# A change to a kernel

A Trainium2 kernel in raw Bass. Each change is traced through the code before it is run; then its result is given, and at the end why.

## The inputs

From the reference program:

~~~python
kernel_name = 'mk_adaln_d1_jaxref_r4_04c994'
~~~

The reference program's inputs, by name, type and shape:

~~~text
L0_attn_hidden_states: float32 [4, 512, 512]
L0_attn_Wq: float32 [512, 384]
L0_attn_Wk: float32 [512, 384]
L0_attn_Wv: float32 [512, 768]
L0_attn_Wa: float32 [512, 6]
L0_attn_Wb: float32 [512, 6]
L0_attn_Wg: float32 [512, 768]
L0_attn_Wo: float32 [768, 512]
L0_attn_conv_wq: float32 [384, 4]
L0_attn_conv_wk: float32 [384, 4]
L0_attn_conv_wv: float32 [768, 4]
L0_attn_A_log: float32 [6]
L0_attn_dt_bias: float32 [6]
L0_attn_norm_weight: float32 [128]
L0_ffn_w_gate: float32 [2048, 512]
L0_ffn_w_up: float32 [2048, 512]
L0_ffn_w_down: float32 [512, 2048]
L0_c: float32 [4, 512]
L0_wmod: float32 [512, 3072]
~~~

## The kernel

This version passes the check below. Parts that the changes do not touch are left out, as marked.

~~~python
import numpy as np
import concourse.bass as bass
from concourse import mybir
NB, SEQ, D, H, DK, DV, FF = 4, 512, 512, 6, 64, 128, 2048
NS = SEQ // 128
HEADS = [0, 2, 4, 1, 3, 5]
EPS = 1e-5
NT1 = 19
CONSTS = ["ident", "SG", "LE", "CH0", "CH1", "BO", "ON", "EP", "LL"]
def constants():
    i = np.arange(128)
    r, c = i[:, None], i[None, :]
    same = (r // 64) == (c // 64)
    m = {
        "ident": r == c,
        "SG": (r > c) & same,
        "LE": (r <= c) & same,
        "CH0": (r < 64) & (c >= 0),
        "CH1": (r >= 64) & (c >= 0),
        "BO": same,
        "ON": np.full((128, 128), 1.0 / 128),
        "EP": np.full((128, 128), EPS * DK),
        "LL": same & (r % 64 >= 32) & (c % 64 < 32),
    }
    cols = [m[n].astype(np.float32) for n in CONSTS]
    sel = np.zeros((128, NB * 128), np.float32)
    for b in range(NB):
        sel[b, b * 128:(b + 1) * 128] = 1.0
    extra = np.zeros((128, 8), np.float32)
    extra[:, 0] = EPS
    extra[:, 1] = 1.0
    return np.ascontiguousarray(np.concatenate(cols + [sel, extra], axis=1))
class Eng:
    def __init__(self, sem):
        self.sem, self.n, self.q, self.seen = sem, 0, [], {}
    def wait(self, *toks):
        for t in toks:
            if t is None:
                continue
            if isinstance(t, (list, tuple)) and t and isinstance(t[0], (list, tuple)):
                self.wait(*t)
                continue
            if not t:
                continue
            sem, v = t
            if self.seen.get(id(sem), 0) < v:
                self.seen[id(sem)] = v
                self.q.append(lambda e, sem=sem, v=v: e.wait_ge(sem, v))
    def op(self, fn, *waits, inc=True):
        self.wait(*waits)
        if not inc:
            self.q.append(fn)
            return None
        self.n += 1
        self.q.append(lambda e: fn(e).then_inc(self.sem, 1))
        return (self.sem, self.n)
    def run(self, e):
        for f in self.q:
            f(e)
class Slot:
    def __init__(self, sem):
        self.sem, self.n = sem, 0
    def start(self, eng, out, in_, *waits):
        eng.wait(*waits)
        self.n += 16
        eng.q.append(lambda e: e.dma_start(out, in_).then_inc(self.sem, 16))
        return (self.sem, self.n)
class Ring:
    def __init__(self, n):
        self.n, self.i, self.free = n, -1, [[] for _ in range(n)]
    def take(self):
        self.i = (self.i + 1) % self.n
        return self.i, self.free[self.i]
def build(nc, x, W1, cw, dtb, alog, nw, Wo, cT, wmod, wg, cst, out):
    f32, f32r = mybir.dt.float32, mybir.dt.float32r
    ALU, ACT = mybir.AluOpType, mybir.ActivationFunctionType
    names = [0]
    def at(off, shape, dt=f32):
        names[0] += 1
        n = 4
        for s in shape[1:]:
            n *= s
        assert off % 32 == 0 and off + n <= 229216, (off, n)
        return nc.alloc_sbuf_tensor_at(f"t{names[0]}", shape, dt, offset=off)
    class Map:
        def __init__(self, base):
            self.p = base
        def new(self, shape, dt=f32):
            n = 4
            for s in shape[1:]:
                n *= s
            t = at(self.p, shape, dt)
            self.p += (n + 31) // 32 * 32
            return t
    scrU = nc.dram_tensor("scrU", (16, 128, 15, 128), f32).ap()
    scrA = nc.dram_tensor("scrA", (NS, 96, 32, 32), f32).ap()
    scrP = nc.dram_tensor("scrP", (NS, 96, 32, 32), f32).ap()
    scrX = nc.dram_tensor("scrX", (16, 128, D), f32).ap()
    M = Map(16384)
    NC_ = len(CONSTS) * 128
    cs = M.new([128, NC_ + 512 + 8])
    C = {n: cs[:, i * 128:(i + 1) * 128] for i, n in enumerate(CONSTS)}
    sel = cs[0:4, NC_:NC_ + 512]
    epsc, onec = cs[:, NC_ + 512:NC_ + 513], cs[:, NC_ + 513:NC_ + 514]
    ident = C["ident"]
# ... lines 106 to 111 left out
    EX = M.new([128, NS, 4, 24])
    GC = M.new([128, NS, 2, NB, 3])
    mv, rs = M.new([128, 16, 2]), M.new([128, 16])
    st6 = M.new([128, 2, 6])
    kT = M.new([128, 3, NB * SEQ])
    P = M.new([128, NS, 24, 128])
    top = M.p
    A_ = Map(top)
# ... lines 120 to 123 left out
    Wlo = [A_.new([128, 4, 128], f32r) for _ in range(2)]
    Y = [A_.new([128, SEQ]) for _ in range(2)]
    O = [A_.new([128, SEQ]) for _ in range(3)]
    Am = A_.new([128, 24, 128])
    GMT = A_.new([128, H, 128])
    EV = A_.new([128, H, 128])
    Ab = [A_.new([128, H, 128]) for _ in range(2)]
    nAp, Pp, tmp = A_.new([96, 32, 32]), A_.new([96, 32, 32]), A_.new([96, 256])
    assert A_.p <= 229216, A_.p
    p_off = top - NS * 24 * 128 * 4
    S_ = Map(p_off)
    wm = [S_.new([128, 4, 512]) for _ in range(2)]
    modn = S_.new([4, 6, 512])
    X = [S_.new([128, D]) for _ in range(3)]
    XN = [S_.new([128, D]) for _ in range(2)]
    HF = [S_.new([128, 4, 128]) for _ in range(2)]
# ... lines 140 to 142 left out
    w_off = a_after_h + 11 * 2048 + 24 * 512
    Wearly = [at(w_off + i * 2048, [128, 4, 128], f32r) for i in range(4)]
    WH, WL = Whi + Wearly[0:2], Wlo + Wearly[2:4]
# ... lines 146 to 150 left out
    B_ = Map(top)
    S = B_.new([128, NB * 3, 128])
    Sg = B_.new([128, 3, 128])
    U = [B_.new([128, 15, 128]) for _ in range(2)]
# ... lines 155 to 161 left out
    XB = [B_.new([128, D]) for _ in range(2)]
    YB = [B_.new([128, D]) for _ in range(2)]
# ... lines 164 to 169 left out
    XC = [c0.new([128, D]) for _ in range(2)]
    XNC = [c0.new([128, D]) for _ in range(2)]
    hfc_off = c0.p
    HFC = [c0.new([128, 4, 128]) for _ in range(2)]
    XC += [at(hfc_off + i * 2048, [128, D]) for i in range(2)]
    SI = [c0.new([128, 512]) for _ in range(2)]
    XF = [at(c0.p + i * 2048, [128, D]) for i in range(4)]
    FH = [c0.new([128, 512], f32r) for _ in range(4)]
    FL = [c0.new([128, 512], f32r) for _ in range(4)]
    assert c0.p <= top, (c0.p, top)
    GF = at(a_after_h, [128, 512])
    C_ = Map(229216 - 9 * 6144)
# ... lines 182 to 187 left out
    PSt = nc.alloc_psum_tensor("ps", [128, 8, 512], f32)
    def bank(i):
        return PSt[:, i, :]
    def pair(i):
        return PSt[:, 2 * i:2 * i + 2, 0:384].rearrange("p a (m t) -> p a m t", m=3)
    def heads(t):
        return t.rearrange("p (a m) t -> p a m t", a=2)
    nsem = [0]
    def sem():
        nsem[0] += 1
        return nc.alloc_semaphore(f"s{nsem[0]}")
    PE, V, SC, G, SY = (Eng(sem()) for _ in range(5))
    def slots(n):
        return [Slot(sem()) for _ in range(n)]
    def bc(ap, axis, shape):
        return ap.unsqueeze(axis).broadcast_to(shape)
    def mm(o, l, r, start, stop, last=False, *waits):
        return PE.op(lambda e: e.matmul(o, l, r, start=start, stop=stop, skip_group_check=True), *waits, inc=last)
    def mm3(o, lh, ll, rh, rl, first, stop, last=False):
        mm(o, lh, rh, first, False)
        mm(o, ll, rh, False, False)
        return mm(o, lh, rl, False, stop, last)
    def tr(o, i, idn, last=False, *waits):
        return PE.op(lambda e: e.transpose(o, i, idn), *waits, inc=last)
    def act(o, i, f, *waits, **k):
        return SC.op(lambda e: e.activation(o, i, f, **k), *waits)
    def tt(E, o, a, b, op, *waits):
        return E.op(lambda e: e.tensor_tensor(o, a, b, op), *waits)
    def ts(E, o, a, s1, s2, o1, o2, *waits):
        if s2 is None:
            return E.op(lambda e: e.tensor_scalar(o, a, s1, None, o1), *waits)
        return E.op(lambda e: e.tensor_scalar(o, a, s1, s2, o1, o2), *waits)
    def stt(o, a, s, b, o1, o2, *waits):
        return V.op(lambda e: e.scalar_tensor_tensor(o, a, s, b, o1, o2), *waits)
    def cp(E, o, i, *waits):
        return E.op(lambda e: e.tensor_copy(o, i), *waits)
# ... lines 224 to 227 left out
    def load_x(u):
        s, b = u // 4, u % 4
        r, free = x_ring.take()
        return r, x_slots[r].start(SY, X[r][:, :], x[b, s * 128:(s + 1) * 128, :], free)
    order = [s * 4 + b for b in range(4) for s in range(4)]
    xl = [load_x(order[0]), load_x(order[1])]
    t_id = k_id.start(SY, cs[:, 0:128], cst[:, 0:128])
# ... lines 235 to 239 left out
    def load_mod(i):
        r, free = wm_ring.take()
        t_wm.append((r, wm_slots[r].start(SY, wm[r][:, :, :], wmod[:, :, i * 512:(i + 1) * 512], free)))
    load_mod(0)
    load_mod(1)
    t_cst = Slot(sem()).start(SY, cs[:, 128:NC_ + 512], cst[:, 128:NC_ + 512])
# ... lines 246 to 251 left out
    WSEQ = [0, 1, 2, 3] + [4 + n for n in tiles]
# ... lines 253 to 255 left out
    def load_w(j):
        r, free = w_ring.take()
        return r, w_slots[r].start(SY, Wraw[r][:, :, :], W1[WSEQ[j]], free)
# ... lines 259 to 262 left out
    bfree = [[] for _ in range(8)]
    def split_w(j, ld):
        r, t = ld
        h, free = wh_ring.take()
        a = act(WH[h][:, :, :], Wraw[r][:, :, :], ACT.Copy, t, free)
        b = tt(V, WL[h][:, :, :], Wraw[r][:, :, :], WH[h][:, :, :].bitcast(f32), ALU.subtract, a, free)
        w_ring.free[r] = [b]
        return h, b
    def mod_rows(i):
        r, t = t_wm[i]
        bk = 6 + i % 2
        PE.wait(t, t_silu, bfree[bk])
        for k in range(4):
            tk = mm(bank(bk)[0:4, :], cTt[:, k, :], wm[r][:, k, :], k == 0, k == 3, k == 3)
        wm_ring.free[r] = [tk]
        if i in (1, 4):
            tm = ts(V, modn[:, i, :], bank(bk)[0:4, :], 1.0, None, ALU.add, None, tk)
        else:
            tm = cp(V, modn[:, i, :], bank(bk)[0:4, :], tk)
        bfree[bk] = [tm]
        return tm
    def mod_cols(i, dst, tm):
        PE.wait(tm, t_id, bfree[6])
        for k in range(4):
            tk = tr(bank(6)[:, k * 4:k * 4 + 4], modn[:, i, k * 128:(k + 1) * 128], ident[0:4, 0:4], k == 3)
        t = cp(V, modT[:, dst, :, :].rearrange("p k b -> p (k b)"), bank(6)[:, 0:16], tk)
        bfree[6] = [t]
        return t
    hf_free = [[], []]
    xn_free = [[], []]
    st_free = [[], []]
    def rstd(u, src, t_src):
        n = u % 2
        a = V.op(lambda e: e.bn_stats(st6[:, n, :], src), t_src, st_free[n])
        a = V.op(lambda e: e.bn_aggr(mv[:, u, :], st6[:, n, :]), a)
        st_free[n] = [a]
        l = act(rs[:, u:u + 1], mv[:, u, 1:2], ACT.Ln, a, bias=epsc)
        return act(rs[:, u:u + 1], rs[:, u:u + 1], ACT.Exp, l, scale=-0.5)
    def norms(us, src, stats, XNs, HFs, i_sh, i_sc, t_mod, ring, base, res):
        N, st = len(us), {}
        for n in range(N + 3):
            if n >= 3:
                u, o = us[n - 3], st[n - 3]
                c = (u % 4) * SEQ + (u // 4) * 128
                lo = tt(G, Hlo[:, :, c:c + 128], HFs[o["m"]][:, :, :], Hhi[:, :, c:c + 128].bitcast(f32),
                        ALU.subtract, o["hi"])
                hf_free[o["m"]] = [lo]
                res[u] = lo
            if n >= 2 and n - 2 < N:
                u, o = us[n - 2], st[n - 2]
                b, m = u % 4, n % 2
                c = b * SEQ + (u // 4) * 128
                hs = []
                for k in range(4):
                    i_, o_ = bank(o["bk"])[:, k * 128:(k + 1) * 128], HFs[m][:, k, :]
                    s1, s2 = modT[:, i_sc, k, b:b + 1], modT[:, i_sh, k, b:b + 1]
                    if n % 2:
                        hs.append(ts(V, o_, i_, s1, s2, ALU.mult, ALU.add, o["tk"], t_mod, hf_free[m]))
                    else:
                        hs.append(act(o_, i_, ACT.Identity, o["tk"], t_mod, hf_free[m], scale=s1, bias=s2))
                ring.free[o["r"]] = [hs[3]]
                o["hi"] = act(Hhi[:, :, c:c + 128], HFs[m][:, :, :], ACT.Copy, hs[3])
                o["m"] = m
            if n >= 1 and n - 1 < N:
                u, o = us[n - 1], st[n - 1]
                m = n % 2
                t_xn = ts(V, XNs[m][:, :], o["x"], mv[:, u, 0:1], rs[:, u:u + 1], ALU.subtract, ALU.mult, o["l"],
                          xn_free[m])
                o["rd"].append(t_xn)
                o["r"], free = ring.take()
                o["bk"] = base + o["r"]
                PE.wait(t_xn, free, t_id)
                for k in range(4):
                    tk = tr(bank(o["bk"])[:, k * 128:(k + 1) * 128], XNs[m][:, k * 128:(k + 1) * 128], ident, k == 3)
                xn_free[m] = [tk]
                o["tk"] = tk
            if n < N:
                xt, t, rd = src(n)
                st[n] = {"x": xt, "l": rstd(us[n], xt, [t, t_ep]) if stats else t, "rd": rd}
            yield
    wl = [load_w(0), load_w(1)]
    def src_x(n):
        r, t = xl[n]
        rd = []
        x_ring.free[r] = rd
        return X[r][:, :], t, rd
    t_hn = {}
    n_ring = Ring(2)
    t_m = []
    def norm_x():
        for n, _ in enumerate(norms(order, src_x, True, XN, HF, 0, 1, t_m, n_ring, 4, t_hn)):
            if 3 <= n + 2 < 16:
                xl.append(load_x(order[n + 2]))
            yield
    nrm = norm_x()
    next(nrm)
    next(nrm)
    m0, m1 = mod_rows(0), mod_rows(1)
    t_m += [mod_cols(0, 0, m0), mod_cols(1, 1, m1)]
    for _ in range(5):
        next(nrm)
    load_mod(2)
    load_mod(3)
    def late_mods(early):
        tms = early + [mod_rows(4), mod_rows(5)]
        t_sb, t_cb = mod_cols(3, 2, tms[1]), mod_cols(4, 3, tms[2])
        for n, i in ((0, 2), (1, 5)):
            src = modn[:, i, :]
            a = stt(gnat[:, n, :], src, -1.0, src, ALU.mult, ALU.max, tms[i - 2])
            a = ts(V, gnat[:, n, :], gnat[:, n, :], 0.25, None, ALU.max, None, a)
            c_ = ts(V, sgn[:, n, :], src, 0.0, 2.0, ALU.is_ge, ALU.mult, a)
            c_ = ts(V, sgn[:, n, :], sgn[:, n, :], -1.0, None, ALU.add, None, c_)
            t = tt(V, gnat[:, n, :], gnat[:, n, :], sgn[:, n, :], ALU.mult, c_)
        return t_sb, t_cb, t
    pr = Ring(4)
    def project(h, tw, b):
        i, free = pr.take()
        PE.wait(free, tw, t_hn[12 + b])
        c = slice(b * SEQ, (b + 1) * SEQ)
        for k in range(4):
            t = mm3(bank(i), WH[h][:, k, :], WL[h][:, k, :], Hhi[:, k, c], Hlo[:, k, c], k == 0, k == 3, k == 3)
        return i, t
    y_ring, o_ring = Ring(2), Ring(3)
    o_slots = slots(3)
    def conv(i, t, j, dst=None):
        y, free = y_ring.take() if dst is None else (None, [])
        p, yy = bank(i), Y[y] if dst is None else dst
        w = lambda n: cwt[:, j, n:n + 1]
        a = act(yy[:, :], p, ACT.Copy, t, free, t_cw, scale=w(3))
        for n in (2, 1, 0):
            d = 3 - n
            a = stt(yy[:, d:SEQ], p[:, 0:SEQ - d], w(n), yy[:, d:SEQ], ALU.mult, ALU.add, a)
        pr.free[i] = [a]
        return y, a
    t_scrU = {}
    def store_unit(o, t, tile, b):
        dst = scrU.rearrange("(s b) p j t -> b j p s t", b=4)[b, tile]
        src = O[o][:, :].rearrange("p (s t) -> p s t", s=4)
        tk = o_slots[o].start(SY, dst, src, t)
        o_ring.free[o] = [tk]
        t_scrU[(tile, b)] = tk
    def next_w(j):
        got_w = split_w(j, wl[j])
        if j + 2 < NT1:
            wl.append(load_w(j + 2))
        return got_w
    hw = [next_w(j) for j in range(4)]
    t_k = {}
# ... lines 411 to 423 left out
            load_mod(5)
    wh_ring = Ring(2)
    wh_ring.free = [[t], [t]]
    gm_free, ev_free, ab_free = [t], [t], [t]
    SC.q.append(lambda e: e.preload_act_table_set("silu_and_others"))
    for b in range(4):
        for m in range(3):
            c = kT[:, m, b * SEQ:(b + 1) * SEQ]
            t_k[(m, b)] = act(c, c, ACT.Silu, t_k[(m, b)])
    t_sb, t_cb, t_gn = late_mods(early)
    PE.wait(t_ab, t_id, t_cst, bfree[7])
    for u in range(16):
        s, b = u // 4, u % 4
        tk = tr(bank(7)[:, u * 12:u * 12 + 12], ab[:, b * SEQ + s * 128:b * SEQ + s * 128 + 128],
                ident[0:12, 0:12], u == 15)
    t_z = cp(V, zt[:, :, :].rearrange("p u c -> p (u c)"), bank(7)[:, 0:192], tk)
    bfree[7] = [t_z]
# ... lines 441 to 447 left out
    t_g = tt(V, g[:, :, :], z3[:, :, :], bc(nexpA[:, :], 1, sh), ALU.mult, a, t_nexp)
    a = act(z2[:, :, :], zt[:, :, 6:12], ACT.Exp, a, scale=-1.0)
    a = ts(V, z2[:, :, :], z2[:, :, :], 1.0, None, ALU.add, None, a)
    t_be = V.op(lambda e: e.reciprocal(beta[:, :, :], z2[:, :, :]), a)
    t_nb = ts(V, nbeta[:, :, :], beta[:, :, :], -1.0, None, ALU.mult, None, t_be)
    nk = 0
    t_kn = {}
    sq_free = [[], []]
    for b in range(4):
        for m in range(3):
            c = slice(b * SEQ, (b + 1) * SEQ)
            bk = 4 + nk % 2
            yb = nk % 2
            nk += 1
            a = tt(G, Y[yb][:, :], kT[:, m, c], kT[:, m, c], ALU.mult, t_k[(m, b)], sq_free[yb], y_ring.free[yb])
            t = mm(bank(bk), C["BO"], Y[yb][:, :], True, True, True, a, bfree[bk])
            a = act(Y[yb][:, :], bank(bk), ACT.Ln, t)
            bfree[bk] = [a]
            a = act(Y[yb][:, :], Y[yb][:, :], ACT.Exp, a, scale=-0.5)
            t_kn[(m, b)] = tt(V, kT[:, m, c], kT[:, m, c], Y[yb][:, :], ALU.mult, a)
            sq_free[yb] = [t_kn[(m, b)]]
            y_ring.free[yb] = [t_kn[(m, b)]]
    t_kb = [t_kn[(2, b)] for b in range(4)]
    SC.q.append(lambda e: e.preload_act_table_set("silu_and_others"))
    setup_done = [list(t_hn.values()), xn_free, hf_free, t_sb, t_cb, t_gn]
    pairs = Ring(2)
    pairs.free = [[bfree[4], bfree[5], n_ring.free], [bfree[6], bfree[7]]]
    def pfree(i, t):
        pairs.free[i] = [t]
    ab_ring = Ring(2)
    a_slots = [slots(4), slots(4)]
    ab_ring.free = [ab_free, ab_free]
    Ams = [P[:, 3, :, :], Am[:, :, :], P[:, 3, :, :], Am[:, :, :]]
    am_free = [[] for _ in range(NS)]
    t_am = {}
    t_ex, a_out, t_pz, din, t_P = {}, {}, {}, {}, {}
    gms = [GMT, EV]
    gms_free = [gm_free, ev_free]
    def decay_mult(u, GMx, free_gm):
        return tt(V, GMx[:, :, :], bc(C["SG"], 1, [128, H, 128]), bc(g[:, u, :], 2, [128, H, 128]), ALU.mult,
                  t_g, t_cst, free_gm)
    def decay_exp(a, GMx, Ex, free_e):
        p, free = pairs.take()
        PE.wait(a, free)
        for par in range(2):
            t = mm(PSt[:, 4 + 2 * p + par, 0:384], C["LE"], GMx[:, 3 * par:3 * par + 3, :], True, True, par == 1)
        e = act(heads(Ex), pair(2 + p), ACT.Exp, t, free_e)
        pfree(p, e)
        return t, e
    def sums(s):
        p, free = pairs.take()
        bk = bank(4 + 2 * p)
        rhs = g[:, 4 * s:4 * s + 4, :].rearrange("p u h -> p (u h)")
        PE.wait(free, t_g, t_cst)
        for n, w in enumerate(("LE", "SG", "CH0", "CH1")):
            t = mm(bk[:, n * 24:n * 24 + 24], C[w], rhs, n == 0, True, n == 3)
        e = act(EX[:, s, :, :].rearrange("p n h -> p (n h)"), bk[:, 0:96], ACT.Exp, t)
        pfree(p, e)
        v = EX[:, s, :, :].rearrange("p n (b a m) -> p n b a m", b=4, a=2)
        for par in range(2):
            q = slice(64 * par, 64 * par + 64)
            for c in range(2):
                a = cp(V, GC[q, s, c, :, :], v[q, 2 + c, :, par, :], e)
        w = tt(V, nbg[:, 4 * s:4 * s + 4, :].rearrange("p u h -> p (u h)"),
               nbeta[:, 4 * s:4 * s + 4, :].rearrange("p u h -> p (u h)"), EX[:, s, 0, :], ALU.mult, e, t_nb)
        t_ex[s] = w
    def inverse_1(s):
        e_free = setup_done if s < 3 else am_free[2]
        a_free = [setup_done, [], am_free[0], am_free[1]][s]
        gm = [decay_mult(s * 4 + b, gms[b], gms_free[b]) for b in range(2)]
        yield
        SC.q.append(lambda e: e.preload_act_table_set("natural_log_exp_and_others"))
        E = []
        for b in range(4):
            t, e = decay_exp(gm[b], gms[b % 2], P[:, s, b * 6:b * 6 + 6, :], e_free)
            gms_free[b % 2] = [t]
            E.append(e)
            if b < 2:
                gm.append(decay_mult(s * 4 + b + 2, gms[b % 2], gms_free[b % 2]))
        sums(s)
        SC.q.append(lambda e: e.preload_act_table_set("silu_and_others"))
        yield
        toks, am = [], []
        for b in range(4):
            u = s * 4 + b
            p, free = pairs.take()
            PE.wait(free, t_kb[b])
            for m in range(3):
                for par in range(2):
                    r = slice(64 * par, 64 * par + 64)
                    kk = kT[r, m, b * SEQ + s * 128:b * SEQ + s * 128 + 128]
                    t = mm(PSt[:, 4 + 2 * p + par, m * 128:m * 128 + 128], kk, kk, True, True, m == 2 and par == 1)
            i, free = ab_ring.take()
            ev = a = tt(V, heads(Ab[i][:, :, :]), pair(2 + p), heads(P[:, s, b * 6:b * 6 + 6, :]), ALU.mult, t, E[b],
                        free)
            pfree(p, a)
            a = tt(G, Ab[i][:, :, :], Ab[i][:, :, :], bc(nbeta[:, u, :], 2, [128, H, 128]), ALU.mult, a, t_nb)
            am.append(tt(G, Ams[s][:, b * 6:b * 6 + 6, :], Ab[i][:, :, :], bc(C["LL"], 1, [128, H, 128]), ALU.mult,
                         a, a_free))
            d = []
            for k in range(4):
                q = slice(32 * k, 32 * k + 32)
                d.append(a_slots[i][k].start(SY, scrA[s, k * 24 + b * 6:k * 24 + b * 6 + 6].rearrange("h t i -> t h i"),
                                             Ab[i][q, :, q], a))
            ab_ring.free[i] = [am[-1]] + d
            toks += d
            yield
        a_out[s], t_am[s] = toks, am
        t_pz[s] = G.op(lambda e: e.memset(P[:, s, :, :], 0.0), ev)
    nap_slot, pp_slot = slots(1)[0], slots(1)[0]
    pin_slots = slots(4)
    pp_free = []
    def inverse_2(s):
        nonlocal pp_free
        t = nap_slot.start(SY, nAp[:, :, :], scrA[s], a_out[s], pp_free)
        a = G.op(lambda e: e.memset(Pp[:, :, :], 0.0), pp_free)
        dg = Pp[:, :, :].rearrange("p a b -> p (a b)")[:, 0:1024:33]
        a = G.op(lambda e: e.memset(dg, 1.0), a)
        yield
        V.wait(t)
        for j in range(31):
            n, w = j + 1, 31 - j
            tm = tmp[:, 0:n * w].rearrange("p (c t) -> p c t", c=n)
            a = tt(V, tm, Pp[:, 0:n, j:j + 1].broadcast_to([96, n, w]),
                   bc(nAp[:, j + 1:32, j], 1, [96, n, w]), ALU.mult, a)
            a = tt(V, Pp[:, 0:n, j + 1:32], Pp[:, 0:n, j + 1:32], tm, ALU.add, a)
            if j % 4 == 3:
                yield
        o = pp_slot.start(SY, scrP[s], Pp[:, :, :], a)
        pp_free = [a, o]
        din[s] = []
        for k in range(4):
            q = slice(32 * k, 32 * k + 32)
            din[s].append(pin_slots[k].start(SY, P[q, s, :, q],
                                             scrP[s, k * 24:k * 24 + 24].rearrange("h c t -> c h t"), o, t_pz[s]))
    def merge(s):
        for b in range(4):
            hb = slice(b * 6, b * 6 + 6)
            tT = V.op(lambda e, hb=hb: e.transpose(GMT[:, :, :], P[:, s, hb, :]), din[s], t_pz[s], gms_free[0])
            p, free = pairs.take()
            PE.wait(free, din[s], t_pz[s], t_am[s][b])
            for h_ in range(6):
                t = mm(PSt[:, 4 + 2 * p + h_ // 3, (h_ % 3) * 128:(h_ % 3) * 128 + 128], Ams[s][:, b * 6 + h_, :],
                       P[:, s, b * 6 + h_, :], True, True, h_ == 5)
            am_free[s].append(t)
            v = act(heads(EV[:, :, :]), pair(2 + p), ACT.Copy, t, gms_free[1])
            pfree(p, v)
            yield
            p, free = pairs.take()
            PE.wait(free, v, tT)
            for h_ in range(6):
                t2 = mm(PSt[:, 4 + 2 * p + h_ // 3, (h_ % 3) * 128:(h_ % 3) * 128 + 128], GMT[:, h_, :],
                        EV[:, h_, :], True, True, h_ == 5)
            gms_free[:] = [[t2], [t2]]
            for c in range(2):
                q, w = slice(64 * c, 64 * c + 32), slice(64 * c + 32, 64 * c + 64)
                a = cp(V, heads(P[:, s, hb, :])[q, :, :, w], pair(2 + p)[q, :, :, w], t2, tT)
            pfree(p, a)
            t_P[(s, b)] = a
            yield
    lanes = [[(0, 2, inverse_1, 0), (4, 2, inverse_1, 1), (15, 2, merge, 0), (19, 2, inverse_1, 2), (24, 2, merge, 1),
              (34, 2, merge, 2), (38, 2, inverse_1, 3), (53, 2, merge, 3)],
             [(5, 1, inverse_2, 0), (14, 1, inverse_2, 1), (24, 1, inverse_2, 2), (43, 1, inverse_2, 3)]]
    running = [None, None]
    def side_work(slot):
        for l, lane in enumerate(lanes):
            if running[l] is None and lane and lane[0][0] <= slot:
                _, steps, f, s_ = lane.pop(0)
                running[l] = (steps, f(s_))
            if running[l]:
                for _ in range(running[l][0]):
                    if next(running[l][1], "end") == "end":
                        running[l] = None
                        break
    slot = 0
    for n, tile in enumerate(tiles):
        h, tw = next_w(4 + n)
        for b in range(4):
            i, t = project(h, tw, b)
            o, free = o_ring.take()
            if tile >= 9:
                a = act(O[o][:, :], bank(i), ACT.Silu, t, free)
                pr.free[i] = [a]
            else:
                y, a = conv(i, t, 3 + tile)
                a = act(O[o][:, :], Y[y][:, :], ACT.Silu, a, free)
                y_ring.free[y] = [a]
            store_unit(o, a, tile, b)
            if b == 3:
                wh_ring.free[h] = [t]
            side_work(slot)
            slot += 1
    while any(running) or any(lanes):
        side_work(99)
    SC.q.append(lambda e: e.preload_act_table_set("natural_log_exp_and_others"))
    p_ready = [t_P[(3, 3)], (V.sem, V.n), (PE.sem, PE.n), (SC.sem, SC.n), (G.sem, G.n)]
    stores = [t_scrU[k] for k in t_scrU]
# ... lines 645 to 649 left out
    V.wait(allA)
    SC.wait(allA)
    G.wait(allA)
    t_s0 = V.op(lambda e: e.memset(S[:, :, :], 0.0))
    t_d0 = V.op(lambda e: e.memset(dl[:, :, :], 0.0))
    def gate_rows(n, dst):
        for b in range(NB):
            p, free = pairs.take()
            bk = bank(4 + 2 * p)
            t = mm(bk, sel[:, b * 128:(b + 1) * 128], gnat[:, n, :], True, True, True, free, t_gn)
            a = act(dst[:, b, :], bk, ACT.Copy, t)
            pfree(p, a)
        return a
# ... lines 663 to 670 left out
    def load_u(u):
        r, free = u_ring.take()
        return r, u_slots[r].start(SY, U[r][:, :, :], scrU[u], allA, stores, free)
# ... lines 674 to 684 left out
        p, free = pairs.take()
# ... lines 686 to 690 left out
        n_, free = r2["Kd"].take()
# ... lines 692 to 697 left out
        p, free = pairs.take()
        PE.wait(free)
        for h_ in range(6):
            t = tr(PSt[:, 4 + 2 * p + h_ // 3, (h_ % 3) * 128:(h_ % 3) * 128 + 128], U[r][:, 3 + h_, :], ident, h_ == 5)
        n_, free = r2["Vb"].take()
# ... lines 703 to 707 left out
        gm, e = decay_exp(decay_mult(u, GMb, gmb_free), GMb, Eb[:, :, :], eb_free)
        gmb_free = [gm]
        yield
        p, free = pairs.take()
# ... lines 712 to 719 left out
        n_, free = r2["QgT"].take()
        o["QgT"] = n_
        act(QgT[n_][:, :, :].rearrange("p m t -> p (m t)"), bank(4 + 2 * p)[:, 0:384], ACT.Copy, t, free)
        n_, free = r2["WT"].take()
# ... lines 724 to 727 left out
        p, free = pairs.take()
# ... lines 729 to 737 left out
        p, free = pairs.take()
        PE.wait(free, a)
        for h_ in range(6):
            t = tr(PSt[:, 4 + 2 * p + h_ // 3, (h_ % 3) * 128:(h_ % 3) * 128 + 128], PAn[:, h_, :], ident, h_ == 5)
        pan_free = [t]
        n_, free = r2["PAT"].take()
# ... lines 744 to 812 left out
    def load_xb(u):
        s, b = u // 4, u % 4
        r, free = xb_ring.take()
        xbl[u] = (r, xb_slots[r].start(SY, XB[r][:, :], x[b, s * 128:(s + 1) * 128, :], allA, free))
# ... lines 817 to 828 left out
        p, free = pairs.take()
# ... lines 830 to 843 left out
        u_ring.free[r] = [a, o["t_o"], t]
# ... lines 845 to 847 left out
        p, free = pairs.take()
        PE.wait(free, a, t_wo)
        for h_ in range(6):
# ... lines 851 to 853 left out
        k, free = x1_ring.take()
# ... lines 855 to 857 left out
        xb_ring.free[xr] = [a]
        t_r = rstd(u, YB[k][:, :], [a])
        t_x1[u] = x1_slots[k].start(SY, scrX[u], YB[k][:, :], a)
        x1_ring.free[k] = [t_x1[u], t_r]
# ... lines 862 to 867 left out
    def split_ff(r, t):
        nonlocal graw_free
        a = act(Ghi[r][:, :, :], Graw[:, :, :], ACT.Copy, t, gw.free[r])
        b_ = tt(V, Glo[r][:, :, :], Graw[:, :, :], Ghi[r][:, :, :].bitcast(f32), ALU.subtract, a, gw.free[r])
        graw_free = [b_]
        return b_
    def load_ff(j):
        t = graw_slot.start(SY, Graw[:, :, :], wg[j], graw_free)
        r, free = gw.take()
        return r, split_ff(r, t)
    fw = {}
    def weave(*gens):
        gens = [g_ for g_ in gens if g_ is not None]
        while gens:
            for g_ in list(gens):
                if next(g_, "end") == "end":
                    gens.remove(g_)
# ... lines 885 to 899 left out
    pairs.free = [[], []]
    xf_slots, xc_slots, xc_ring = slots(4), slots(4), Ring(4)
    def load_xc(u, *w):
        r, free = xc_ring.take()
        return r, xc_slots[r].start(SY, XC[r][:, :], scrX[u], t_x1[u], free, *w)
# ... lines 905 to 908 left out
    def src_c(n):
        rd = []
        if n < 4:
            f_first.append(rd)
            return XF[n][:, :], xf[n], rd
        r, t = xl[n]
        xc_ring.free[r] = rd
        return XC[r][:, :], t, rd
    def norm_c():
        xc_ring.n = 2
        for n, _ in enumerate(norms(order, src_c, False, XNC, HFC, 2, 3, [t_sb, t_cb], Ring(1), 7, t_hc)):
            if 4 <= n + 1 < 16:
                xl[n + 1] = load_xc(order[n + 1])
            yield
    nrm = norm_c()
    for _ in range(7):
        next(nrm)
    t_gb = gate_rows(1, gbB)
    fw[1] = (1, split_ff(1, fw[1][1]))
    gub = Ring(4)
    yb = Ring(3)
    yb.free = [[pairs.free[0]], [], [pairs.free[1]]]
    si_ring, f_ring = Ring(2), Ring(4)
    f_ring.free = [list(r_) for r_ in f_first]
# ... lines 933 to 936 left out
    NG = 8
# ... lines 938 to 986 left out
        for k, w, _ in fs:
# ... lines 988 to 1017 left out
        def _(e):
            SY.run(e)
        @block.tensor
        def _(e):
            PE.run(e)
        @block.vector
        def _(e):
            V.run(e)
        @block.scalar
        def _(e):
            SC.run(e)
        @block.gpsimd
        def _(e):
            G.run(e)
def tiles(w, n):
    return np.ascontiguousarray(w.reshape(4, 128, n, 128).transpose(2, 1, 0, 3))
def kernel(**inputs):
# ... lines 1035 to 1037 left out
    A = lambda n: v["L0_attn_" + n]
# ... lines 1039 to 1064 left out
    h = {k: nc.dram_tensor("in_" + k, a.shape, mybir.dt.from_np(a.dtype), kind="ExternalInput").ap()
         for k, a in arrays.items()}
    out = nc.dram_tensor("out", (NB, SEQ, D), mybir.dt.float32, kind="ExternalOutput").ap()
# ... lines 1068 to 1072 left out
~~~

## The check

Each version is built for the chip and then run in the instruction-level simulator with its race detector on. The run must end, and the outputs must be finite and agree with the reference within bounds. A version can fail by a data race, a semaphore race, a deadlock, NaN or inf, wrong values, a read of memory that it has not written, or a refusal by the build. The simulator fills memory that was never written with NaN and refuses most reads of bytes that still belong to an earlier tile.

## Change 1, to the kernel above

~~~diff
--- before.py
+++ after.py
@@ -6,7 +6,7 @@
 HEADS = [0, 2, 4, 1, 3, 5]
 EPS = 1e-5
 NT1 = 19
-CONSTS = ["ident", "SG", "LE", "CH0", "CH1", "BO", "ON", "EP", "LL"]
+CONSTS = ["ident", "SG", "LE", "CH0", "CH1", "BO", "ON", "EP"]
 def constants():
     i = np.arange(128)
     r, c = i[:, None], i[None, :]
@@ -20,7 +20,6 @@
         "BO": same,
         "ON": np.full((128, 128), 1.0 / 128),
         "EP": np.full((128, 128), EPS * DK),
-        "LL": same & (r % 64 >= 32) & (c % 64 < 32),
     }
     cols = [m[n].astype(np.float32) for n in CONSTS]
     sel = np.zeros((128, NB * 128), np.float32)
@@ -31,8 +30,8 @@
     extra[:, 1] = 1.0
     return np.ascontiguousarray(np.concatenate(cols + [sel, extra], axis=1))
 class Eng:
-    def __init__(self, sem):
-        self.sem, self.n, self.q, self.seen = sem, 0, [], {}
+    def __init__(self, sem, serial=False):
+        self.sem, self.n, self.q, self.seen, self.serial = sem, 0, [], {}, serial
     def wait(self, *toks):
         for t in toks:
             if t is None:
@@ -48,6 +47,8 @@
                 self.q.append(lambda e, sem=sem, v=v: e.wait_ge(sem, v))
     def op(self, fn, *waits, inc=True):
         self.wait(*waits)
+        if self.serial:
+            self.wait((self.sem, self.n))
         if not inc:
             self.q.append(fn)
             return None
@@ -124,11 +125,13 @@
     Wlo = [A_.new([128, 4, 128], f32r) for _ in range(2)]
     Y = [A_.new([128, SEQ]) for _ in range(2)]
     O = [A_.new([128, SEQ]) for _ in range(3)]
-    Am = A_.new([128, 24, 128])
+    Am = A_.new([128, NS, 24, 32])
     GMT = A_.new([128, H, 128])
     EV = A_.new([128, H, 128])
     Ab = [A_.new([128, H, 128]) for _ in range(2)]
-    nAp, Pp, tmp = A_.new([96, 32, 32]), A_.new([96, 32, 32]), A_.new([96, 256])
+    p3 = top - 24 * 128 * 4
+    nAps, Pps = [A_.new([96, 32, 32]), at(p3, [96, 32, 32])], [A_.new([96, 32, 32]), at(p3 + 4096, [96, 32, 32])]
+    tmps = [A_.new([96, 256]), at(p3 + 8192, [96, 256])]
     assert A_.p <= 229216, A_.p
     p_off = top - NS * 24 * 128 * 4
     S_ = Map(p_off)
@@ -196,7 +199,8 @@
     def sem():
         nsem[0] += 1
         return nc.alloc_semaphore(f"s{nsem[0]}")
-    PE, V, SC, G, SY = (Eng(sem()) for _ in range(5))
+    PE, V, SC, SY = (Eng(sem()) for _ in range(4))
+    G = Eng(sem(), serial=True)
     def slots(n):
         return [Slot(sem()) for _ in range(n)]
     def bc(ap, axis, shape):
@@ -300,16 +304,16 @@
         return act(rs[:, u:u + 1], rs[:, u:u + 1], ACT.Exp, l, scale=-0.5)
     def norms(us, src, stats, XNs, HFs, i_sh, i_sc, t_mod, ring, base, res):
         N, st = len(us), {}
-        for n in range(N + 3):
-            if n >= 3:
-                u, o = us[n - 3], st[n - 3]
+        for n in range(N + 4):
+            if n >= 4:
+                u, o = us[n - 4], st[n - 4]
                 c = (u % 4) * SEQ + (u // 4) * 128
                 lo = tt(G, Hlo[:, :, c:c + 128], HFs[o["m"]][:, :, :], Hhi[:, :, c:c + 128].bitcast(f32),
                         ALU.subtract, o["hi"])
                 hf_free[o["m"]] = [lo]
                 res[u] = lo
-            if n >= 2 and n - 2 < N:
-                u, o = us[n - 2], st[n - 2]
+            if n >= 3 and n - 3 < N:
+                u, o = us[n - 3], st[n - 3]
                 b, m = u % 4, n % 2
                 c = b * SEQ + (u // 4) * 128
                 hs = []
@@ -323,19 +327,22 @@
                 ring.free[o["r"]] = [hs[3]]
                 o["hi"] = act(Hhi[:, :, c:c + 128], HFs[m][:, :, :], ACT.Copy, hs[3])
                 o["m"] = m
-            if n >= 1 and n - 1 < N:
-                u, o = us[n - 1], st[n - 1]
+            if n >= 2 and n - 2 < N:
+                o = st[n - 2]
                 m = n % 2
-                t_xn = ts(V, XNs[m][:, :], o["x"], mv[:, u, 0:1], rs[:, u:u + 1], ALU.subtract, ALU.mult, o["l"],
-                          xn_free[m])
-                o["rd"].append(t_xn)
                 o["r"], free = ring.take()
                 o["bk"] = base + o["r"]
-                PE.wait(t_xn, free, t_id)
+                PE.wait(o["xn"], free, t_id)
                 for k in range(4):
                     tk = tr(bank(o["bk"])[:, k * 128:(k + 1) * 128], XNs[m][:, k * 128:(k + 1) * 128], ident, k == 3)
                 xn_free[m] = [tk]
                 o["tk"] = tk
+            if n >= 1 and n - 1 < N:
+                u, o = us[n - 1], st[n - 1]
+                m = (n + 1) % 2
+                o["xn"] = ts(V, XNs[m][:, :], o["x"], mv[:, u, 0:1], rs[:, u:u + 1], ALU.subtract, ALU.mult, o["l"],
+                             xn_free[m])
+                o["rd"].append(o["xn"])
             if n < N:
                 xt, t, rd = src(n)
                 st[n] = {"x": xt, "l": rstd(us[n], xt, [t, t_ep]) if stats else t, "rd": rd}
@@ -359,7 +366,7 @@
     next(nrm)
     m0, m1 = mod_rows(0), mod_rows(1)
     t_m += [mod_cols(0, 0, m0), mod_cols(1, 1, m1)]
-    for _ in range(5):
+    for _ in range(6):
         next(nrm)
     load_mod(2)
     load_mod(3)
@@ -384,7 +391,7 @@
         return i, t
     y_ring, o_ring = Ring(2), Ring(3)
     o_slots = slots(3)
-    def conv(i, t, j, dst=None):
+    def conv(i, t, j, dst=None, between=lambda: None):
         y, free = y_ring.take() if dst is None else (None, [])
         p, yy = bank(i), Y[y] if dst is None else dst
         w = lambda n: cwt[:, j, n:n + 1]
@@ -392,6 +399,7 @@
         for n in (2, 1, 0):
             d = 3 - n
             a = stt(yy[:, d:SEQ], p[:, 0:SEQ - d], w(n), yy[:, d:SEQ], ALU.mult, ALU.add, a)
+            between()
         pr.free[i] = [a]
         return y, a
     t_scrU = {}
@@ -424,13 +432,9 @@
             load_mod(5)
     wh_ring = Ring(2)
     wh_ring.free = [[t], [t]]
-    gm_free, ev_free, ab_free = [t], [t], [t]
+    SQ = [at(w_off, [128, 3, SEQ]), at(w_off + 6144, [128, 3, SEQ])]
+    sq_free = [[t], [t]]
     SC.q.append(lambda e: e.preload_act_table_set("silu_and_others"))
-    for b in range(4):
-        for m in range(3):
-            c = kT[:, m, b * SEQ:(b + 1) * SEQ]
-            t_k[(m, b)] = act(c, c, ACT.Silu, t_k[(m, b)])
-    t_sb, t_cb, t_gn = late_mods(early)
     PE.wait(t_ab, t_id, t_cst, bfree[7])
     for u in range(16):
         s, b = u // 4, u % 4
@@ -450,39 +454,49 @@
     a = ts(V, z2[:, :, :], z2[:, :, :], 1.0, None, ALU.add, None, a)
     t_be = V.op(lambda e: e.reciprocal(beta[:, :, :], z2[:, :, :]), a)
     t_nb = ts(V, nbeta[:, :, :], beta[:, :, :], -1.0, None, ALU.mult, None, t_be)
-    nk = 0
-    t_kn = {}
-    sq_free = [[], []]
-    for b in range(4):
-        for m in range(3):
-            c = slice(b * SEQ, (b + 1) * SEQ)
-            bk = 4 + nk % 2
-            yb = nk % 2
-            nk += 1
-            a = tt(G, Y[yb][:, :], kT[:, m, c], kT[:, m, c], ALU.mult, t_k[(m, b)], sq_free[yb], y_ring.free[yb])
-            t = mm(bank(bk), C["BO"], Y[yb][:, :], True, True, True, a, bfree[bk])
-            a = act(Y[yb][:, :], bank(bk), ACT.Ln, t)
-            bfree[bk] = [a]
-            a = act(Y[yb][:, :], Y[yb][:, :], ACT.Exp, a, scale=-0.5)
-            t_kn[(m, b)] = tt(V, kT[:, m, c], kT[:, m, c], Y[yb][:, :], ALU.mult, a)
-            sq_free[yb] = [t_kn[(m, b)]]
-            y_ring.free[yb] = [t_kn[(m, b)]]
-    t_kb = [t_kn[(2, b)] for b in range(4)]
-    SC.q.append(lambda e: e.preload_act_table_set("silu_and_others"))
-    setup_done = [list(t_hn.values()), xn_free, hf_free, t_sb, t_cb, t_gn]
+    t_kb, t_sq = {}, {}
+    mods = {}
+    setup_done = [list(t_hn.values()), xn_free, hf_free]
+    def k_square(b):
+        kk = kT[:, :, b * SEQ:(b + 1) * SEQ]
+        a = act(kk, kk, ACT.Silu, [t_k[(m, b)] for m in range(3)])
+        t_sq[b] = tt(G, SQ[b % 2][:, :, :], kk, kk, ALU.mult, a, sq_free[b % 2])
+    def k_norm():
+        k_square(0)
+        yield
+        for b in range(4):
+            y = SQ[b % 2]
+            kk = kT[:, :, b * SEQ:(b + 1) * SEQ]
+            PE.wait(t_sq[b], t_cst, pairs.free)
+            for m in range(3):
+                t = mm(bank(4 + m), C["BO"], y[:, m, :], True, True, m == 2)
+            SC.q.append(lambda e: e.preload_act_table_set("natural_log_exp_and_others"))
+            a = act(y[:, :, :], PSt[:, 4:7, :], ACT.Ln, t)
+            pairs.free = [[a], [a]]
+            a = act(y[:, :, :], y[:, :, :], ACT.Exp, a, scale=-0.5)
+            SC.q.append(lambda e: e.preload_act_table_set("silu_and_others"))
+            t_kb[b] = tt(V, kk, kk, y[:, :, :], ALU.mult, a)
+            sq_free[b % 2] = [t_kb[b]]
+            if b < 3:
+                k_square(b + 1)
+            if b == 1:
+                bfree[:] = [[a]] * 8
+                mods["sb"], mods["cb"], mods["gn"] = late_mods(early)
+                setup_done.append(list(mods.values()))
+                pairs.free = [pairs.free[0], [a] + bfree[6] + bfree[7]]
+            yield
     pairs = Ring(2)
     pairs.free = [[bfree[4], bfree[5], n_ring.free], [bfree[6], bfree[7]]]
     def pfree(i, t):
         pairs.free[i] = [t]
     ab_ring = Ring(2)
     a_slots = [slots(4), slots(4)]
-    ab_ring.free = [ab_free, ab_free]
-    Ams = [P[:, 3, :, :], Am[:, :, :], P[:, 3, :, :], Am[:, :, :]]
-    am_free = [[] for _ in range(NS)]
+    for q in (0, 64):
+        t_am0 = G.op(lambda e, q=q: e.memset(Am[q:q + 32, :, :, :], 0.0), t_g, t_nb, t_z)
     t_am = {}
     t_ex, a_out, t_pz, din, t_P = {}, {}, {}, {}, {}
-    gms = [GMT, EV]
-    gms_free = [gm_free, ev_free]
+    gms = [GMT, EV, Ab[0], Ab[1]]
+    gm_free, ev_free = [], []
     def decay_mult(u, GMx, free_gm):
         return tt(V, GMx[:, :, :], bc(C["SG"], 1, [128, H, 128]), bc(g[:, u, :], 2, [128, H, 128]), ALU.mult,
                   t_g, t_cst, free_gm)
@@ -512,18 +526,21 @@
                nbeta[:, 4 * s:4 * s + 4, :].rearrange("p u h -> p (u h)"), EX[:, s, 0, :], ALU.mult, e, t_nb)
         t_ex[s] = w
     def inverse_1(s):
-        e_free = setup_done if s < 3 else am_free[2]
-        a_free = [setup_done, [], am_free[0], am_free[1]][s]
-        gm = [decay_mult(s * 4 + b, gms[b], gms_free[b]) for b in range(2)]
+        nonlocal gm_free, ev_free
+        e_free = setup_done if s < 3 else pp_free[1]
+        if s == 0:
+            gm_free, ev_free = [t_kb[3], t_kb[2]], [t_kb[3], t_kb[2]]
+            ab_ring.free = [gm_free, gm_free]
+        gf = [gm_free, ev_free, ab_ring.free[0], ab_ring.free[1]]
+        gm = [decay_mult(s * 4 + b, gms[b], gf[b]) for b in range(4)]
         yield
         SC.q.append(lambda e: e.preload_act_table_set("natural_log_exp_and_others"))
         E = []
         for b in range(4):
-            t, e = decay_exp(gm[b], gms[b % 2], P[:, s, b * 6:b * 6 + 6, :], e_free)
-            gms_free[b % 2] = [t]
+            t, e = decay_exp(gm[b], gms[b], P[:, s, b * 6:b * 6 + 6, :], e_free)
             E.append(e)
-            if b < 2:
-                gm.append(decay_mult(s * 4 + b + 2, gms[b % 2], gms_free[b % 2]))
+        gm_free, ev_free = [t], [t]
+        ab_ring.free = [[t], [t]]
         sums(s)
         SC.q.append(lambda e: e.preload_act_table_set("silu_and_others"))
         yield
@@ -542,8 +559,10 @@
                         free)
             pfree(p, a)
             a = tt(G, Ab[i][:, :, :], Ab[i][:, :, :], bc(nbeta[:, u, :], 2, [128, H, 128]), ALU.mult, a, t_nb)
-            am.append(tt(G, Ams[s][:, b * 6:b * 6 + 6, :], Ab[i][:, :, :], bc(C["LL"], 1, [128, H, 128]), ALU.mult,
-                         a, a_free))
+            for c in range(2):
+                q = slice(64 * c + 32, 64 * c + 64)
+                t = cp(G, Am[q, s, b * 6:b * 6 + 6, :], Ab[i][q, :, 64 * c:64 * c + 32], a, t_am0)
+            am.append(t)
             d = []
             for k in range(4):
                 q = slice(32 * k, 32 * k + 32)
@@ -551,94 +570,121 @@
                                              Ab[i][q, :, q], a))
             ab_ring.free[i] = [am[-1]] + d
             toks += d
+            if b == 3:
+                a_out[s], t_am[s] = toks, am
+                t_pz[s] = G.op(lambda e: e.memset(P[:, s, :, :], 0.0), ev)
             yield
-        a_out[s], t_am[s] = toks, am
-        t_pz[s] = G.op(lambda e: e.memset(P[:, s, :, :], 0.0), ev)
-    nap_slot, pp_slot = slots(1)[0], slots(1)[0]
+    nap_slots, pp_slots = slots(2), slots(2)
     pin_slots = slots(4)
-    pp_free = []
-    def inverse_2(s):
-        nonlocal pp_free
-        t = nap_slot.start(SY, nAp[:, :, :], scrA[s], a_out[s], pp_free)
-        a = G.op(lambda e: e.memset(Pp[:, :, :], 0.0), pp_free)
+    pp_free = [[], setup_done]
+    def inverse_2(s, E, x):
+        nAp, Pp, tmp = nAps[x], Pps[x], tmps[x]
+        t = nap_slots[x].start(SY, nAp[:, :, :], scrA[s], a_out[s], pp_free[x])
+        a = G.op(lambda e: e.memset(Pp[:, :, :], 0.0), pp_free[x])
         dg = Pp[:, :, :].rearrange("p a b -> p (a b)")[:, 0:1024:33]
         a = G.op(lambda e: e.memset(dg, 1.0), a)
         yield
-        V.wait(t)
+        E.wait(t)
         for j in range(31):
             n, w = j + 1, 31 - j
             tm = tmp[:, 0:n * w].rearrange("p (c t) -> p c t", c=n)
-            a = tt(V, tm, Pp[:, 0:n, j:j + 1].broadcast_to([96, n, w]),
+            a = tt(E, tm, Pp[:, 0:n, j:j + 1].broadcast_to([96, n, w]),
                    bc(nAp[:, j + 1:32, j], 1, [96, n, w]), ALU.mult, a)
-            a = tt(V, Pp[:, 0:n, j + 1:32], Pp[:, 0:n, j + 1:32], tm, ALU.add, a)
-            if j % 4 == 3:
-                yield
-        o = pp_slot.start(SY, scrP[s], Pp[:, :, :], a)
-        pp_free = [a, o]
+            yield
+            a = tt(E, Pp[:, 0:n, j + 1:32], Pp[:, 0:n, j + 1:32], tm, ALU.add, a)
+            yield
+        o = pp_slots[x].start(SY, scrP[s], Pp[:, :, :], a)
+        pp_free[x] = [a, o]
         din[s] = []
         for k in range(4):
             q = slice(32 * k, 32 * k + 32)
             din[s].append(pin_slots[k].start(SY, P[q, s, :, q],
                                              scrP[s, k * 24:k * 24 + 24].rearrange("h c t -> c h t"), o, t_pz[s]))
     def merge(s):
-        for b in range(4):
-            hb = slice(b * 6, b * 6 + 6)
-            tT = V.op(lambda e, hb=hb: e.transpose(GMT[:, :, :], P[:, s, hb, :]), din[s], t_pz[s], gms_free[0])
-            p, free = pairs.take()
-            PE.wait(free, din[s], t_pz[s], t_am[s][b])
-            for h_ in range(6):
-                t = mm(PSt[:, 4 + 2 * p + h_ // 3, (h_ % 3) * 128:(h_ % 3) * 128 + 128], Ams[s][:, b * 6 + h_, :],
-                       P[:, s, b * 6 + h_, :], True, True, h_ == 5)
-            am_free[s].append(t)
-            v = act(heads(EV[:, :, :]), pair(2 + p), ACT.Copy, t, gms_free[1])
-            pfree(p, v)
+        nonlocal gm_free, ev_free
+        t_e0 = G.op(lambda e: e.memset(EV[:, :, :], 0.0), ev_free)
+        ev_free = [t_e0]
+        for b in range(5):
+            if b:
+                hb = slice(b * 6 - 6, b * 6)
+                p, free = pairs.take()
+                PE.wait(free, v, tT)
+                for h_ in range(6):
+                    t2 = mm(PSt[:, 4 + 2 * p + h_ // 3, (h_ % 3) * 64:(h_ % 3) * 64 + 64], GMT[:, h_, :],
+                            EV[:, h_, :].rearrange("p (c t) -> p c t", c=2)[:, :, 32:64], True, True, h_ == 5)
+                gm_free, ev_free = [t2], [t2]
+                for c in range(2):
+                    q, w = slice(64 * c, 64 * c + 32), slice(64 * c + 32, 64 * c + 64)
+                    src = PSt[q, 4 + 2 * p:6 + 2 * p, 0:192].rearrange("p a (m c t) -> p a m c t", m=3, c=2)[:, :, :, c, :]
+                    a = cp(V, heads(P[:, s, hb, :])[q, :, :, w], src, t2, tT)
+                pfree(p, a)
+                t_P[(s, b - 1)] = a
+            if b < 4:
+                hb = slice(b * 6, b * 6 + 6)
+                tT = V.op(lambda e, hb=hb: e.transpose(GMT[:, :, :], P[:, s, hb, :]), din[s], t_pz[s], gm_free)
+                p, free = pairs.take()
+                PE.wait(free, din[s], t_pz[s], t_am[s][b])
+                for c in range(2):
+                    for h_ in range(6):
+                        t = mm(PSt[64 * c:64 * c + 32, 4 + 2 * p + c, h_ * 32:h_ * 32 + 32],
+                               Am[:, s, b * 6 + h_, :], P[:, s, b * 6 + h_, 64 * c + 32:64 * c + 64], True, True,
+                               h_ == 5)
+                for c in range(2):
+                    q, w = slice(64 * c, 64 * c + 32), slice(64 * c + 32, 64 * c + 64)
+                    v = act(EV[q, :, w], PSt[q, 4 + 2 * p + c, 0:192].rearrange("p (h t) -> p h t", h=6), ACT.Copy, t,
+                            ev_free)
+                pfree(p, v)
             yield
-            p, free = pairs.take()
-            PE.wait(free, v, tT)
-            for h_ in range(6):
-                t2 = mm(PSt[:, 4 + 2 * p + h_ // 3, (h_ % 3) * 128:(h_ % 3) * 128 + 128], GMT[:, h_, :],
-                        EV[:, h_, :], True, True, h_ == 5)
-            gms_free[:] = [[t2], [t2]]
-            for c in range(2):
-                q, w = slice(64 * c, 64 * c + 32), slice(64 * c + 32, 64 * c + 64)
-                a = cp(V, heads(P[:, s, hb, :])[q, :, :, w], pair(2 + p)[q, :, :, w], t2, tT)
-            pfree(p, a)
-            t_P[(s, b)] = a
-            yield
-    lanes = [[(0, 2, inverse_1, 0), (4, 2, inverse_1, 1), (15, 2, merge, 0), (19, 2, inverse_1, 2), (24, 2, merge, 1),
-              (34, 2, merge, 2), (38, 2, inverse_1, 3), (53, 2, merge, 3)],
-             [(5, 1, inverse_2, 0), (14, 1, inverse_2, 1), (24, 1, inverse_2, 2), (43, 1, inverse_2, 3)]]
-    running = [None, None]
-    def side_work(slot):
+    lanes = [[(0, 1, k_norm()), (5, 1, inverse_1(0)), (11, 1, inverse_1(1)), (17, 1, inverse_1(2)), (26, 1, merge(0)),
+              (35, 1, inverse_1(3)), (41, 1, merge(1)), (46, 1, merge(2)), (55, 1, merge(3))],
+             [(12, 6, inverse_2(0, V, 0)), (24, 6, inverse_2(2, V, 0)), (41, 6, inverse_2(3, V, 0))],
+             [(17, 4, inverse_2(1, G, 1))]]
+    running = [None] * 3
+    left = [0] * 3
+    def begin(slot):
         for l, lane in enumerate(lanes):
             if running[l] is None and lane and lane[0][0] <= slot:
-                _, steps, f, s_ = lane.pop(0)
-                running[l] = (steps, f(s_))
-            if running[l]:
-                for _ in range(running[l][0]):
-                    if next(running[l][1], "end") == "end":
-                        running[l] = None
-                        break
+                running[l] = lane.pop(0)
+            left[l] = running[l][1] if running[l] else 0
+    def side(l, n=99):
+        while running[l] and left[l] and n:
+            left[l] -= 1
+            n -= 1
+            if next(running[l][2], "end") == "end":
+                running[l] = None
+                if lanes[l] and lanes[l][0][0] <= slot:
+                    running[l] = lanes[l].pop(0)
+                    left[l] += 1
     slot = 0
+    SC.q.append(lambda e: e.preload_act_table_set("silu_and_others"))
+    nxt = next_w(4)
     for n, tile in enumerate(tiles):
-        h, tw = next_w(4 + n)
+        h, tw = nxt
         for b in range(4):
+            if b == 1 and n < 14:
+                nxt = next_w(5 + n)
+            begin(slot)
             i, t = project(h, tw, b)
             o, free = o_ring.take()
             if tile >= 9:
                 a = act(O[o][:, :], bank(i), ACT.Silu, t, free)
                 pr.free[i] = [a]
             else:
-                y, a = conv(i, t, 3 + tile)
+                y, a = conv(i, t, 3 + tile, between=lambda: side(1, 1))
                 a = act(O[o][:, :], Y[y][:, :], ACT.Silu, a, free)
                 y_ring.free[y] = [a]
             store_unit(o, a, tile, b)
             if b == 3:
                 wh_ring.free[h] = [t]
-            side_work(slot)
+            side(0)
+            side(1)
+            side(2)
             slot += 1
     while any(running) or any(lanes):
-        side_work(99)
+        begin(99)
+        for l in range(3):
+            side(l)
+    t_sb, t_cb, t_gn = mods["sb"], mods["cb"], mods["gn"]
     SC.q.append(lambda e: e.preload_act_table_set("natural_log_exp_and_others"))
     p_ready = [t_P[(3, 3)], (V.sem, V.n), (PE.sem, PE.n), (SC.sem, SC.n), (G.sem, G.n)]
     stores = [t_scrU[k] for k in t_scrU]
@@ -921,7 +967,7 @@
                 xl[n + 1] = load_xc(order[n + 1])
             yield
     nrm = norm_c()
-    for _ in range(7):
+    for _ in range(8):
         next(nrm)
     t_gb = gate_rows(1, gbB)
     fw[1] = (1, split_ff(1, fw[1][1]))
~~~

### Trace

1. Hunks in order.
   - `CONSTS` loses "LL". `Eng` gains `serial`, and G becomes serial.
   - `Am` becomes `[128, NS, 24, 32]`. `nAps/Pps/tmps` are doubled, the second set lying at `p3`, inside `P[:,3]`.
   - `norms` is one stage deeper, and the warm-up counts go 5→6 and 7→8.
   - `conv` gains `between`.
   - The k normalisation becomes the generator `k_norm`, with `SQ` at `w_off` and banks 4-6. `late_mods` moves inside it.
   - `inverse_1` uses four decay buffers and fills `Am` by copies.
   - `inverse_2(s, E, x)` runs on V or G, with `nap_slots` and `pp_slots` doubled; `pin_slots` is unchanged.
   - `merge` is pipelined with 32-wide blocks.
   - There are three lanes with new start slots. `next_w` is fetched one tile ahead.

2. Sizes. Old `Am` was 24*128*4 = 12288 bytes per partition; the new one is 4*24*32*4 = 12288, so the `A_` total is unchanged. At `p3` the second set takes 4096 + 4096 + 1024 = 9216 of the 12288 bytes of `P[:,3]`. `SQ` takes 2*6144 = 12288, which equals GMT + EV + two Ab at 3072 each, if `w_off` is the start of GMT. The offset 11*2048 + 24*512 matches two raw weight tiles, Whi, Wlo, Y, three O and Am. Removing LL shifts every later constant through `NC_` on both sides.

3. `norms`. Item i is normalised at n = i+1 with m = (i+2)%2 = i%2, and transposed at n = i+2 with m = i%2: the same XN. The identity stage at i+3 stores `o["m"]`, and the subtraction at i+4 reads it. X is reloaded after step n for item n+2, whose slot held item n-1; its `rd` gained `o["xn"]` in that same step. This holds.

4. `k_norm` against the decay buffers. Can GMT be written by V while `SQ` is live? `inverse_1(0)` sets `gm_free, ev_free = [t_kb[3], t_kb[2]]` and gives the same to both Ab buffers; those are the last readers of each `SQ`. Six steps of lane 0 cover slots 0 to 5, so `t_kb[3]` exists at slot 4, before `inverse_1(0)` begins in slot 5. `late_mods` runs at b = 1 after `bfree[:] = [[a]] * 8`, and `pairs.free` then includes banks 6 and 7.

5. `Am` and `merge`. Partitions 0-31 and 64-95 are zeroed, and 32-63 and 96-127 come from Ab. The moving operand `P[:, s, .., 64c+32:64c+64]` is non-zero only in rows 64c+32 to 64c+63, because P was cleared (`t_pz`) and refilled on its diagonal blocks. Thus M = 32 results land at partitions 64c with the product of chunk c alone. EV is zeroed by G before the partial writes, and `v` waits `ev_free`. The second product reads 64 columns per head, and the copy selects half c. The arithmetic agrees with the old masked form.

6. `P[:,3]` reuse. `pp_free[1]` starts as `setup_done`, which covers XN and HF in that range and later gains the mods. `inverse_1(3)` takes `e_free = pp_free[1]`, so `inverse_2(1)` must be built first. Its generator has 1 + 62 yields, hence 64 calls; at 4 per slot from slot 17 it finishes in slot 32. `inverse_1(3)` begins at 35 and finds `[a, o]`. Closed.

7. Generators versus their inputs. Lane 0: `inverse_1(0)` sets `a_out[0]` in slot 10, `inverse_1(1)` in 16, `inverse_1(2)` in 22, `inverse_1(3)` in 40. Lane 1 needs 64 calls at 6 per slot: s=0 spans slots 12-22, s=2 spans 24-34, s=3 spans 41-51. Lane 2: s=1 spans 17-32. `merge(0)` starts at 26, `merge(1)` at 41, `merge(2)` at 46, `merge(3)` at 55. Every `din[s]` exists when its merge is built.

8. Semaphores of the doubled path. `nap_slots[x]` and `pp_slots[x]` are per x, and each reuse waits `pp_free[x]`, which holds the previous store token. `a_slots` is reused only after V waited the earlier DMAs, through `free` inside one s and through `gf` from one s to the next. Both close.

9. `pin_slots`: four semaphores shared by all s. `din[s].append(pin_slots[k].start(SY, P[q, s, :, q], ...` yields targets 16, 32, 48, 64 in build order: s=0 in slot 22, s=1 in slot 32, s=2 in slot 34, s=3 in slot 51. Is each group complete before the next one is issued?
   - s=0 before s=1: `merge(0)` from slot 26 makes PE wait `din[0]`, ACT's `v` waits PE, and later stores make SY wait on ACT's later count. By slot 32 SY has passed that. Ordered.
   - s=1 before s=2: the first waiter on `din[1]` is `merge(1)` in slot 41. Between slots 32 and 34 SY issues output stores and possibly a weight load, then the scrP store for s=2, which waits V's last `a`. V's queue up to there holds conv, weight splits and `inverse_2(2)`, none waiting on `din[1]`. The pins of s=2 wait only `o` on `pp_slots[0]` and `t_pz[2]`, a G memset from slot 22.

10. Could the order come from the shared SY queue or from the gap in time? The Trainium skill's DMA page says completion is not FIFO per issuing engine, and warns that with two DMAs in flight on one semaphore a wait can pass before the first has landed. So `merge(1)`'s wait for 32 on `pin_slots[k]` could be met by the 16 of s=1 or the 16 of s=2, if the two are in flight together. The two P regions are disjoint, but in that case PE and V would read `P[:,1]` while its fill is unordered.

11. Was this present before? Formerly all `inverse_2` ran on V in one lane, and `merge(1)` from slot 24 put V's wait on `din[1]` ahead of the last V operations of `inverse_2(2)`; its scrP store, and hence its pins, came after. Moving s=1 to G and `merge(1)` to slot 41 removed that chain.

12. s=2 before s=3: `merge(2)` starts at 46, and its waits pass through PE and ACT to SY before slot 51. Only the s=1/s=2 pair lacks such a chain.

13. Weighing. Values, space and deadlock checks closed. The likely open place is the four `pin_slots` semaphores, where no chain through `merge` orders the s=1 and s=2 increments. A data race on `P[:,1]` would be the same fault seen from memory; the semaphore ambiguity would be met first, when the s=2 pins are issued and the wait for 32 stands. The forecast is a semaphore race.

Verdict before the run: it fails with a semaphore race (chance of passing: 15 in 100).

### Result

The version passed the check.

## Why change 1 passed

A near version failed with a data race:

~~~text
RaceCondition: Serialization hazard (Pool instruction with Q7 core 4 writing SBUF partitions 64-79 then Pool instruction with Q7 core 0 writing SBUF partitions 64-79): the earlier instruction is Pool instruction #33 and engine Pool is only synchronized with Pool instructions through #31 when the current instruction issues; two Q7 cores both reading, or both writing, the same 16 SBUF partitions at the same time can corrupt data and hang the Pool engine (seen on trn2 hardware). Make the Pool engine wait for the earlier instruction's completion before it issues the current one.
Earlier instruction:
[cut]
~~~

From that version to this one (the hunks that bear on the fault; 14 others are left out):

~~~diff
--- before.py
+++ after.py
@@ -31,6 +31,6 @@
     return np.ascontiguousarray(np.concatenate(cols + [sel, extra], axis=1))
 class Eng:
-    def __init__(self, sem):
-        self.sem, self.n, self.q, self.seen = sem, 0, [], {}
+    def __init__(self, sem, serial=False):
+        self.sem, self.n, self.q, self.seen, self.serial = sem, 0, [], {}, serial
     def wait(self, *toks):
         for t in toks:
@@ -48,4 +48,6 @@
     def op(self, fn, *waits, inc=True):
         self.wait(*waits)
+        if self.serial:
+            self.wait((self.sem, self.n))
         if not inc:
             self.q.append(fn)
@@ -198,5 +200,6 @@
         nsem[0] += 1
         return nc.alloc_semaphore(f"s{nsem[0]}")
-    PE, V, SC, G, SY = (Eng(sem()) for _ in range(5))
+    PE, V, SC, SY = (Eng(sem()) for _ in range(4))
+    G = Eng(sem(), serial=True)
     def slots(n):
         return [Slot(sem()) for _ in range(n)]
~~~

The riskiest new accesses are Pool instructions that start off partition 0: `memset(Am[q:q + 32, :, :, :], 0.0)` with q = 64, and `cp(G, Am[q, s, ...` at 32 and 96. Q7 cores are counted from the operand's start partition. At start 64, core 0 owns 64-79; at start 0, core 4 does. The near version's message names exactly that: core 4, then core 0, writing 64-79, with Pool synchronised only through #31 while #33 is outstanding. Among the printed Pool operands only the q = 64 memset starts at 64, so it is very likely the later one; the earlier is some instruction starting at 0 and reaching partition 64, whose identity the message cuts off.

The deciding rule comes from the message. The Trainium skill's GPSIMD page supports its premise: consecutive Pool instructions are not a barrier between cores.

What closes it is `G = Eng(sem(), serial=True)` with `self.wait((self.sem, self.n))` in `op`. Before each Pool instruction, Pool waits for its own full count, and every Pool `op` here increments. The near version lacks these lines. The kernel before the change had no printed Pool compute operand starting off 0, so in the printed lines the core map never shifted.

The trace in hindsight. No step visited the Pool core map. Step 1 notes "G becomes serial" and step 5 gives `Am`'s partitions 0-31, 64-95, 32-63 and 96-127, yet neither asks which engine writes them from which start. The start 64 beside full-width Pool work, and the one line that serialises G, were printed.

The forecast rested on steps 9 to 11 and 13, about `pin_slots`. Their slot counts recount correctly: s=1 pins in slot 32, s=2 in 34, `merge(1)` in 41. The passing version still has those lines, and the checker reported nothing, so step 13's semaphore race is refuted as a forecast for this check. Step 9 noted the wait on `o` but did not ask what its full count proves; step 13 carried step 10's warning straight over. Step 13 also called the semaphore fault and the memory race one fault without any line separating their order.

To carry over. When a change adds Pool instructions whose operands start at different partitions, work out which Q7 core owns each 16-partition group in each, and find the wait on Pool's own completion between them.
